# A change to a kernel

A Trainium2 kernel in Tile. Each change is traced through the code before it is run; then its result is given, and at the end why.

## The inputs

From the reference program:

~~~python
kernel_name = 'mk_conv_seq_d2_conv_nchw128_84f03d'
~~~

The reference program's inputs, by name, type and shape:

~~~text
x: float32 [4, 128, 64, 64]
L0_conv_norm_w: float32 [128]
L0_conv_norm_b: float32 [128]
L0_conv_qkv_w: float32 [384, 128]
L0_conv_qkv_b: float32 [384]
L0_conv_proj_w: float32 [128, 128]
L0_conv_proj_b: float32 [128]
L1_conv_w1: float32 [128, 128, 3, 3]
L1_conv_alpha1: float32 [1]
L1_conv_gamma1: float32 [128]
L1_conv_beta1: float32 [128]
L1_conv_w2: float32 [128, 128, 3, 3]
L1_conv_alpha2: float32 [1]
L1_conv_gamma2: float32 [128]
L1_conv_beta2: float32 [128]
~~~

## The kernel

This version passes the check below. Parts that the changes do not touch are left out, as marked.

~~~python
import math
from contextlib import ExitStack
import concourse.bass as bass
import concourse.tile as tile
from concourse import mybir
from concourse.masks import make_identity
from concourse._compat import with_exitstack
F32 = mybir.dt.float32
AF = mybir.ActivationFunctionType
ALU = mybir.AluOpType
AX = mybir.AxisListType
PSUM = bass.MemoryType.PSUM
P = 128
GROUP = 16
HEADS = 4
D = 32
TAPS = 9
FB = 512
EPS = 1e-5
QN, QP = -4.0, 3.0
SPLIT = 1.5 * 2.0**15
ROUND = 1.5 * 2.0**23
F32R = mybir.dt.float32r
I32 = mybir.dt.int32
LIMIT = 1e12
# ... lines 26 to 51 left out
def _fast(tc, x, norm_w, norm_b, qkv_wt, qkv_b, proj_wt, proj_b,
          w1, alpha1, gamma1, beta1, w2, alpha2, gamma2, beta2, out, outer):
    flag = outer.enter_context(tc.tile_pool(name="flag", bufs=1))
    cnt = flag.tile([1, 1], I32, name="cnt")
    with ExitStack() as ctx:
        ctx.enter_context(tc.manual_schedule())
        _fast_body(ctx, tc, x, norm_w, norm_b, qkv_wt, qkv_b, proj_wt, proj_b,
                   w1, alpha1, gamma1, beta1, w2, alpha2, gamma2, beta2, out, cnt)
    return tc.nc.values_load(cnt[0:1, 0:1], min_val=0, max_val=P)
def _fast_body(ctx, tc, x, norm_w, norm_b, qkv_wt, qkv_b, proj_wt, proj_b,
               w1, alpha1, gamma1, beta1, w2, alpha2, gamma2, beta2, out, cnt):
    nc = tc.nc
    B, C, H, W = x.shape
    assert C == P and W == 64
    N = H * W
    RB = FB // W
    NB = N // FB
    NK = N // P
    KB = FB // P
    SCALE = D ** -0.5
    PW = W + 2
    const = ctx.enter_context(tc.tile_pool(name="const", bufs=1))
    small = ctx.enter_context(tc.tile_pool(name="small", bufs=2))
    def column(v, name):
        t = const.tile([P, 1], F32, name=name)
        nc.gpsimd.dma_start(out=t, in_=v.rearrange("(c o) -> c o", o=1))
        return t
    gavg = const.tile([P, P], F32, name="gavg")
# ... lines 80 to 85 left out
    mhalf = const.tile([P, 1], F32, name="mhalf")
    nc.gpsimd.memset(mhalf, -0.5)
    ones = const.tile([P, D], F32, name="ones")
    nc.gpsimd.memset(ones, 1.0)
    worst = const.tile([P, FB // D], F32, name="worst")
    nc.gpsimd.memset(worst, 0.0)
    nw, nb = column(norm_w, "nw"), column(norm_b, "nb")
    wqkv = const.tile([P, 3 * P], F32, name="wqkv")
    nc.gpsimd.dma_start(out=wqkv, in_=qkv_wt)
    bkq = const.tile([P, 2], F32, name="bkq")
    nc.gpsimd.dma_start(out=bkq[:, 0:1], in_=qkv_b[P : 2 * P].rearrange("(c o) -> c o", o=1))
    nc.gpsimd.dma_start(out=bkq[:, 1:2], in_=qkv_b[0:P].rearrange("(c o) -> c o", o=1))
    bv = const.tile([P, P], F32, name="bv")
    nc.gpsimd.dma_start(out=bv, in_=qkv_b[2 * P : 3 * P].partition_broadcast(P))
    wp = const.tile([P, P], F32, name="wp")
# ... lines 101 to 104 left out
    def rsqrt_eps(var, name):
        r = small.tile([P, 1], F32, name=name, tag="rs")
        nc.vector.tensor_scalar(r, var, EPS, None, ALU.add)
        nc.gpsimd.tensor_tensor(r, r, mhalf, ALU.pow)
        return r
    dram = ctx.enter_context(tc.tile_pool(name="dram", bufs=1, space=bass.MemoryType.DRAM))
    wq = [const.tile([P, TAPS, P], F32R, name="wq0")]
    wqd = dram.tile([P, TAPS, P], F32, name="wqd")
    alpha_s = []
    gfac = 1.0 / math.sqrt(float(P * P * TAPS) * QP)
    def quant_tasks(pool):
        tasks = []
        for i, (w, alpha) in enumerate(((w1, alpha1), (w2, alpha2))):
            al = const.tile([P, 1], F32, name=f"al{i}")
            nc.gpsimd.dma_start(out=al, in_=alpha.partition_broadcast(P))
            t = {n: const.tile([P, 1], F32, name=f"{n}{i}")
                 for n in ("ag", "a_s", "a_c", "a_h", "a_l", "inv", "ninv")}
            alpha_s.append(t["a_s"])
            def scalars(al=al, t=t):
                nc.vector.tensor_scalar(t["ag"], al, gfac, None, ALU.mult)
                nc.vector.tensor_tensor(t["a_s"], al, t["ag"], ALU.subtract)
                nc.vector.tensor_tensor(t["a_s"], t["ag"], t["a_s"], ALU.add)
                nc.vector.tensor_scalar(t["a_c"], t["a_s"], 4097.0, None, ALU.mult)
                nc.vector.tensor_tensor(t["a_h"], t["a_c"], t["a_s"], ALU.subtract)
                nc.vector.tensor_tensor(t["a_h"], t["a_c"], t["a_h"], ALU.subtract)
                nc.vector.tensor_tensor(t["a_l"], t["a_s"], t["a_h"], ALU.subtract)
                nc.vector.reciprocal(t["inv"], t["a_s"])
                nc.vector.tensor_scalar(t["ninv"], t["inv"], -1.0, None, ALU.mult)
                yield
            tasks.append(scalars)
            for c in range(3):
                def taps(i=i, c=c, w=w, t=t):
                    tk, tq = (pool.tile([P, 2, FB], F32, name=f"t{n}{i}{c}", tag=n) for n in "kq")
# ... lines 138 to 165 left out
    kpool = ctx.enter_context(tc.tile_pool(name="kpool", bufs=NB + 1))
    pss = ctx.enter_context(tc.tile_pool(name="pss", bufs=3, space=PSUM))
    psa = ctx.enter_context(tc.tile_pool(name="psa", bufs=2, space=PSUM))
    y0 = [dram.tile([P, N], F32, name=f"y0_{b}") for b in range(B)]
    BR = 2 * RB
    KW = (BR + 2) * PW
    att = ExitStack()
    vpool = att.enter_context(tc.tile_pool(name="vpool", bufs=NB + 1))
    qpool = att.enter_context(tc.tile_pool(name="qpool", bufs=2))
    stage = att.enter_context(tc.tile_pool(name="stage", bufs=1))
    xpool = att.enter_context(tc.tile_pool(name="xpool", bufs=3))
    ppool = att.enter_context(tc.tile_pool(name="ppool", bufs=9))
    rpool = att.enter_context(tc.tile_pool(name="rpool", bufs=1))
    sums = att.enter_context(tc.tile_pool(name="sums", bufs=2))
    wpool = att.enter_context(tc.tile_pool(name="wpool", bufs=1))
    def stack_tile(name):
        return kpool.tile([P, KW], F32R, name=name, tag="k")
    def f32(t):
        return t.bitcast(F32)
    def x_chunk(b, j):
        return x[b].rearrange("c h w -> c (h w)")[:, j * FB : (j + 1) * FB]
    def load_x(b, j):
        t = xpool.tile([P, FB], F32, name=f"x{b}_{j}", tag="x")
        nc.sync.dma_start(out=t, in_=x_chunk(b, j))
        return t
    norm = {}
    def norm_parts(b, st):
        mv = small.tile([P, 2], F32, name=f"mv{b}", tag="mv")
        mean = small.tile([P, 1], F32, name=f"mean{b}", tag="mean")
        dv = small.tile([P, 1], F32, name=f"dv{b}", tag="dv")
        gm = {}
        def zero():
            nc.vector.bn_aggr(mv, st.rearrange("p j s -> p (j s)"))
        def one():
            gm[0] = psa.tile([P, FB], F32, name=f"gm{b}", tag="a")
            nc.tensor.matmul(gm[0][:, 0:1], gavg, mv[:, 0:1], start=True, stop=True)
        def two():
            nc.vector.tensor_tensor(dv, mv[:, 0:1], gm[0][:, 0:1], ALU.subtract)
            nc.vector.scalar_tensor_tensor(dv, dv, dv, mv[:, 1:2], ALU.mult, ALU.add)
            nc.vector.tensor_copy(mean, gm[0][:, 0:1])
        def three():
            gm[1] = psa.tile([P, FB], F32, name=f"gv{b}", tag="a")
            nc.tensor.matmul(gm[1][:, 0:1], gavg, dv, start=True, stop=True)
        def four():
            r = rsqrt_eps(gm[1][:, 0:1], f"gr{b}")
            a = small.tile([P, 1], F32, name=f"ga{b}", tag="ga")
            nc.vector.tensor_tensor(a, r, nw, ALU.mult)
            c = small.tile([P, 1], F32, name=f"gc{b}", tag="gc")
            nc.vector.scalar_tensor_tensor(c, mean, a, nb, ALU.mult, ALU.subtract)
            wn = wpool.tile([P, 3 * P], F32, name=f"wn{b}", tag="wn")
            nc.vector.tensor_scalar(wn, wqkv, a, None, ALU.mult)
            cb = wpool.tile([P, P], F32, name=f"cb{b}", tag="cb")
            nc.vector.tensor_copy(cb, c.to_broadcast([P, P]))
            norm[b] = [wn, c, cb]
        def five():
            wn, c, cb = norm[b]
            gm[2] = psa.tile([P, FB], F32, name=f"gb{b}", tag="a")
            nc.tensor.matmul(gm[2][:, 0:1], wqkv[:, P : 2 * P], c, start=True, stop=True)
            nc.tensor.matmul(gm[2][:, 1:2], wqkv[:, 0:P], c, start=True, stop=True)
        def six():
            b2 = wpool.tile([P, 2], F32, name=f"b2_{b}", tag="b2")
            nc.vector.tensor_tensor(b2, bkq, gm[2][:, 0:2], ALU.subtract)
            norm[b][1] = b2
        def five_v():
            gm[3] = psa.tile([P, FB], F32, name=f"gw{b}", tag="a")
            nc.tensor.matmul(gm[3][:, 0:P], norm[b][2], wqkv[:, 2 * P : 3 * P],
                             start=True, stop=True)
        def six_v():
            bvn = wpool.tile([P, P], F32, name=f"bvn{b}", tag="bvn")
            nc.vector.tensor_tensor(bvn, bv, gm[3][:, 0:P], ALU.subtract)
            norm[b][2] = bvn
# ... lines 237 to 239 left out
    def keep_warm(count):
        t = psa.tile([P, FB], F32, name=f"idle{count}", tag="a")
        for _ in range(count):
            nc.tensor.matmul(t[:, 0:P], gavg, gavg, start=True, stop=True)
    def banded(out, w, x):
        for c in range(HEADS):
            cs = slice(c * D, (c + 1) * D)
            nc.tensor.matmul(out[cs, :], w[:, cs], x, start=True, stop=True)
    def project_parts(b, j, xin, start=False):
        for u, n, shape in ((kd, "kd", [2, P, FB]), (qd, "qd", [2, P, FB]), (vd, "vd", [P, FB])):
            if (b, j) not in u:
                u[b, j] = dram.tile(shape, F32, name=f"{n}{b}_{j}")
        ps = {}
        def bank(what):
            if start and what != "v":
                t = pss.tile([P, 2, FB], F32, name=f"p{what}{b}_{j}", tag="s")
                return t[:, 0, :]
            return psa.tile([P, FB], F32, name=f"p{what}{b}_{j}", tag="a")
        def staged(n, what):
            if start:
                t = ppool.tile([P, HEADS, FB], F32, name=f"{what}st{b}_{j}", tag="p")[:, :n, :]
            else:
                tag = "kq"[j % 2] if what == "q" and b == 0 else what
                t = stage.tile([P, n, FB], F32, name=f"{what}st{b}_{j}", tag=tag)
            return t
        halves = [slice(i * FB // 2, (i + 1) * FB // 2) for i in range(2)]
        def mm(what, o, i):
            if i == 0:
                ps[what] = bank(what)
            cs = halves[i]
            banded(ps[what][:, cs], norm[b][0][:, o : o + P], xin()[:, cs])
        def parts(what, o, dst):
            t = staged(2, what)
            bias = norm[b][1][:, o : o + 1]
            hi, lo = (t[:, i, :].bitcast(F32R) for i in range(2))
            nc.scalar.activation(hi, ps[what], AF.Identity, bias=bias)
            nc.vector.scalar_tensor_tensor(lo, ps[what], bias, t[:, 0, :], ALU.add, ALU.subtract)
            if start and j == 0:
                direct(what, t)
            else:
                (nc.sync if start else nc.gpsimd).dma_start(out=dst[b, j].rearrange("s p n -> p s n"), in_=t)
        def mmv(i):
            if i == 0:
                ps["v"] = bank("v")
            for i in range(i * KB // 2, (i + 1) * KB // 2):
                banded(ps["v"][:, i * P : (i + 1) * P], xin()[:, i * P : (i + 1) * P],
                       norm[b][0][:, 2 * P : 3 * P])
        def evac_v():
            if b == 0:
                v = vs[b, j] = vpool.tile([P, KB, P], F32, name=f"v{b}_{j}", tag="v")
                v = v.rearrange("p i f -> p (i f)")
            else:
                v = staged(1, "v")[:, 0, :]
            nc.vector.tensor_tensor(v.rearrange("p (i f) -> p i f", f=P),
                                    ps["v"].rearrange("p (i f) -> p i f", f=P),
                                    norm[b][2].unsqueeze(1).to_broadcast([P, KB, P]), ALU.add)
            if b > 0:
                nc.gpsimd.dma_start(out=vd[b, j], in_=v)
        return dict(k=(lambda: mm("k", P, 0), lambda: mm("k", P, 1), lambda: parts("k", 0, kd)),
                    q=(lambda: mm("q", 0, 0), lambda: mm("q", 0, 1), lambda: parts("q", 1, qd)),
                    v=(lambda: mmv(0), lambda: mmv(1), evac_v))
    def k_tile(b, j):
        ks[b, j] = stack_tile(f"k{b}_{j}")[:, : 2 * FB].rearrange("p (g n) -> p g n", n=FB)
        return ks[b, j]
    def q_tile(b, j):
        qs[b, j] = qpool.tile([P, 2, 2, FB], F32R, name=f"q{b}_{j}", tag="q")
        return qs[b, j]
    def direct(what, t):
        u = k_tile(0, 0) if what == "k" else q_tile(0, 0)
        engines = (nc.sync, nc.gpsimd) if what == "k" else (nc.scalar, nc.sync, nc.gpsimd)
        for g in range(2):
            for c, s in enumerate((0, 2, 1, 3)):
                i, part = divmod(s, 2)
                h = 2 * g + i
                src = t[h * D : (h + 1) * D, :, :]
                eng = engines[(4 * g + c) % len(engines)]
                if what == "k":
                    eng.dma_start(out=f32(u)[s * D : (s + 1) * D, g, :], in_=src[:, part, :])
                else:
                    eng.dma_start(out=f32(u)[s * D : (s + 1) * D, g, :, :], in_=src)
    def load_k(b, j):
        k = k_tile(b, j)
        for s in range(4):
            i, part = divmod(s, 2)
            src = kd[b, j][part].rearrange("(g i d) n -> i d g n", i=2, d=D)
            nc.sync.dma_start(out=f32(k)[s * D : (s + 1) * D, :, :], in_=src[i])
    def load_v(b, j):
        v = vs[b, j] = vpool.tile([P, KB, P], F32, name=f"v{b}_{j}", tag="v")
        nc.sync.dma_start(out=v.rearrange("p i f -> p (i f)"), in_=vd[b, j])
    def load_q(b, j):
        q = q_tile(b, j)
        src = qd[b, j].rearrange("s (g i d) n -> i g d s n", i=2, d=D)
        for s in range(4):
            for g in range(2):
                nc.sync.dma_start(out=f32(q)[s * D : (s + 1) * D, g, :, :], in_=src[s // 2, g])
    blocks = [(b, qb) for b in range(B) for qb in range(NB)]
    pts, acc, rsum, msum = {}, {}, {}, {}
    MOVED = (4, 9, 14, 19, 24, 28)
    def scores(pair):
# ... lines 339 to 341 left out
        q, k = qs[b, qb], ks[b, kt // KB]
        c0 = (kt % KB) * P
        if half == 0:
            pts[step] = ppool.tile([P, HEADS, FB], F32, name=f"p{n}_{kt}", tag="p")
        s = pss.tile([P, 2, FB], F32, name=f"s{n}_{kt}_{half}", tag="s")
        for part in range(2):
            for i in range(2):
                r = slice(64 * i, 64 * (i + 1))
                nc.tensor.matmul(s[:, i, :], k[r, half, c0 : c0 + P], q[r, half, part, :],
                                 start=(part == 0), stop=(part == 1))
        nc.scalar.activation(pts[step][:, 2 * half : 2 * half + 2, :], s, AF.Exp, scale=SCALE)
    def weights(step, half):
        n, kt = divmod(step, NK)
        v = vs[blocks[n][0], kt // KB]
        pt = pts[step]
        if kt == 0 and half == 0:
            acc[n] = psa.tile([P, FB], F32, name=f"acc{n}", tag="a")
        cs = slice(half * FB // 2, (half + 1) * FB // 2)
        for h in range(HEADS):
            nc.tensor.matmul(acc[n][h * D : (h + 1) * D, cs], v[:, kt % KB, h * D : (h + 1) * D],
                             pt[:, h, cs], start=(kt == 0 and half == 0),
                             stop=(kt == NK - 1 and half == 1))
        if half == 0:
            return
        if kt in MOVED:
            if kt == MOVED[0]:
                msum[n] = rpool.tile([P, HEADS, FB], F32, name=f"rm{n}", tag="rm")
                nc.gpsimd.dma_start(out=msum[n], in_=pt)
            else:
                nc.gpsimd.dma_start(out=msum[n], in_=pt, accum_op=ALU.add)
        elif kt == 1:
            rsum[n] = sums.tile([P, HEADS, FB], F32, name=f"r{n}", tag="r")
# ... lines 374 to 376 left out
    def finish_parts(n):
        b, qb = blocks[n]
        av = rpool.tile([P, FB], F32, name=f"av{n}", tag="av")
        rc = rpool.tile([P, FB], F32, name=f"rc{n}", tag="rc")
        t = {}
        def copy():
            nc.scalar.copy(av, acc[n])
        def total(r, first, end, cs=slice(0, FB)):
            if "l" not in t:
                t["l"] = psa.tile([P, FB], F32, name=f"l{n}", tag="a")
            for h in range(HEADS):
                nc.tensor.matmul(t["l"][h * D : (h + 1) * D, cs], ones, r[:, h, cs],
                                 start=first, stop=end)
        def merge():
            nc.gpsimd.dma_start(out=rsum[n], in_=msum[n], accum_op=ALU.add)
        def evacuate():
            t["ls"] = stage.tile([P, FB], F32, name=f"ls{n}", tag="ls")
            nc.scalar.copy(t["ls"], t["l"])
        def sums(i):
            total(rsum[n], True, True, slice(i * FB // 2, (i + 1) * FB // 2))
            if i == 1:
                evacuate()
        def sums_at_once():
            total(msum[n], True, False)
            total(rsum[n], False, True)
            evacuate()
            for j in range(4):
                cs = slice(j * P, (j + 1) * P)
                nc.vector.reciprocal(rc[:, cs], t["ls"][:, cs])
            weigh()
        def bounds():
            most = [small.tile([P, 1], F32, name=f"most{i}") for i in range(2)]
            for u, m in zip((t["ls"], rc), most):
                nc.vector.tensor_reduce(m, u, AX.X, ALU.max)
                nc.vector.tensor_tensor(worst[:, 0:1], worst[:, 0:1], m, ALU.add)
        def spread():
            t["lq"] = rpool.tile([P, FB // D], F32, name=f"lq{n}", tag="lq")
            nc.sync.dma_start(out=t["lq"], in_=t["ls"][0:P:D, :])
        def invert():
            t["rq"] = rpool.tile([P, FB // D], F32, name=f"rq{n}", tag="rq")
            nc.vector.reciprocal(t["rq"], t["lq"])
            t["rd"] = dram.tile([HEADS, FB], F32, name=f"rd{n}")
            nc.sync.dma_start(out=t["rd"].rearrange("h (j c) -> (h j) c", c=FB // D), in_=t["rq"])
            nc.vector.tensor_tensor(worst, worst, t["lq"], ALU.add)
            nc.vector.tensor_tensor(worst, worst, t["rq"], ALU.add)
        def gather():
            nc.sync.dma_start(out=rc, in_=t["rd"].unsqueeze(1).to_broadcast([HEADS, D, FB]))
        def weigh():
            nc.vector.tensor_tensor(av, av, rc, ALU.mult)
        def residual():
            t["x"] = load_x(b, qb)
        def project():
            t["o"] = psa.tile([P, FB], F32, name=f"po{n}", tag="a")
            banded(t["o"], wp, av)
        def store():
            nc.vector.scalar_tensor_tensor(t["x"], t["o"], bp, t["x"], ALU.add, ALU.add)
            nc.gpsimd.dma_start(out=y0[b][:, qb * FB : (qb + 1) * FB], in_=t["x"])
        return dict(copy=copy, merge=merge, sums=sums, sums_at_once=sums_at_once, bounds=bounds,
                    spread=spread, invert=invert, gather=gather,
                    weigh=weigh, residual=residual, project=project, store=store)
    def band_tile(name):
        return stack_tile(name).rearrange("p (r w) -> p r w", w=PW)
    def border(t, g):
        nc.gpsimd.memset(f32(t)[:, :, 0:1], 0.0)
        nc.gpsimd.memset(f32(t)[:, :, W + 1 : W + 2], 0.0)
        r0, r1 = g * BR - 1, g * BR + BR + 1
        if r0 < 0:
            nc.gpsimd.memset(f32(t)[:, 0, 1 : 1 + W], 0.0)
        if r1 > H:
            nc.gpsimd.memset(f32(t)[:, BR + 1, 1 : 1 + W], 0.0)
        lo, hi = max(r0, 0), min(r1, H)
        return f32(t)[:, lo - r0 : hi - r0, 1 : 1 + W], lo, hi
    def split(t, name):
        hi, lo = band_tile(f"hi{name}"), band_tile(f"lo{name}")
        nc.vector.tensor_copy(hi, f32(t))
        nc.vector.tensor_tensor(lo, f32(t), f32(hi), ALU.subtract)
        return hi, lo
    raw, ready = {}, {}
    def load_band(b, g):
        raw[b, g] = t = band_tile(f"t0_{b}_{g}")
        inner, lo, hi = border(t, g)
        nc.sync.dma_start(out=inner, in_=y0[b].rearrange("p (h w) -> p h w", w=W)[:, lo:hi, :])
    def split_band(b, g):
        ready[0, b, g] = split(raw[b, g], f"0_{b}_{g}")
    halves = [ppool.tile([P, HEADS, FB], F32, name=f"xh{i}", tag="p") for i in range(2)]
    for j in range(NB):
        eng = (nc.sync, nc.scalar)[j % 2]
        eng.dma_start(out=halves[j // 4][:, j % 4, :], in_=x_chunk(0, j))
    table = const.tile([P, 1], F32, name="table")
    nc.scalar.activation(table, mhalf, AF.Exp)
    keep_warm(32)
    st = small.tile([P, NB, 6], F32, name="st0", tag="st")
    for j in range(NB):
        nc.vector.bn_stats(st[:, j, :], halves[j // 4][:, j % 4, :])
    zero, one, two, three, four, five, six, five_v, six_v = norm_parts(0, st)
    zero()
    one()
# ... lines 474 to 480 left out
    def first_chunk(j, what, start):
        return project_parts(0, j, lambda: halves[j // 4][:, j % 4, :], start)[what]
    def load_kv(b, j):
        load_k(b, j)
        load_v(b, j)
# ... lines 486 to 495 left out
    def fetch(b, j):
        xin[b, j] = load_x(b, j)
    def schedule(n, before):
        b, qb = blocks[n]
        todo = []
        ends = [p for p in range(2 * NK - 2) if (2 * n * NK + p) % 3 == 2]
        two = b + 1 < B and qb in ((3, 4, 5) if b == 0 else (2, 3))
        def at_half(p, f):
            todo.append((p, f))
        def add(kt, f):
            todo.append((2 * kt + 1, f))
        def visit(i, first, second, evacuate=None, split=True):
            at_half(ends[i], first)
            e = ends[i + 1 if split else i]
            at_half(e, second)
            if evacuate:
                at_half(e + 1, evacuate)
            return e
        if before:
            add(1, before["merge"])
            e = visit(5 if two or n == 1 else 6, lambda: before["sums"](0), lambda: before["sums"](1),
                      split=not two and n != 1)
            at_half(e + 2, before["spread"])
            at_half(e + 8, before["invert"])
# ... lines 520 to 524 left out
        if n + 1 < len(blocks):
            add(22 if n == 0 else 14, lambda: load_q(*blocks[n + 1]))
        if n == 0:
            for i, what, j in ((0, "k", 5), (2, "v", 4), (4, "k", 6), (6, "v", 5), (8, "k", 7),
                               (10, "q", 1), (12, "v", 6), (14, "v", 7)):
                visit(i, *first_chunk(j, what, False), split=False)
                if what == "k":
                    at_half(ends[i] + 5, lambda j=j: load_k(0, j))
# ... lines 533 to 535 left out
        if n == 1:
            for i, j in zip((1, 3, 8, 10, 12, 14), range(2, NB)):
                if j > 3:
                    at_half(ends[i - 5], lambda j=j: fetch(0, j))
                visit(i, *project_parts(0, j, lambda j=j: xin[0, j])["q"], split=False)
        qn = qb if b else qb - 1
        if b + 1 < B:
            if qn == 1:
                st = small.tile([P, NB, 6], F32, name=f"st{b + 1}", tag="st")
                for j in range(NB):
                    add(3 * j // 2, lambda j=j: fetch(b + 1, j))
                    add(3 * j // 2 + 3, lambda j=j: nc.vector.bn_stats(st[:, j, :], xin[b + 1, j]))
                late[b] = norm_parts(b + 1, st)
                add(15, late[b][0])
                for i in (0, 1):
# ... lines 551 to 557 left out
            if b == 0:
                chunks = {2: (), 3: (0, 1), 4: (2, 3), 5: (4, 5), 6: (6,), 7: (7,)}
            else:
                chunks = {1: (), 2: (0, 1), 3: (2, 3), 4: (4,), 5: (5,), 6: (6,), 7: (7,)}
            for i, j in enumerate(chunks.get(qb, ())):
                p = project_parts(b + 1, j, lambda j=j: xin[b + 1, j])
                if not two:
                    for what, i in dict(k=1, q=10, v=13).items():
                        visit(i, *p[what])
                    continue
                for what, e in (dict(k=3, q=7, v=9) if i == 0 else dict(k=11, q=13, v=15)).items():
                    visit(e, *p[what], split=False)
                if i == 1:
                    add(8, lambda j=j: fetch(b + 1, j))
# ... lines 572 to 582 left out
        elif 0 < b and qb == 0:
            for kt in (3, 12, 17, 22, 26) + ((29,) if b == 1 else ()):
                add(kt, lambda: next(pieces))
        if n == len(blocks) - 1:
# ... lines 587 to 591 left out
        return sorted(todo, key=lambda t: t[0])
    pieces = (piece for task in quant_tasks(stage) for piece in task())
    steps = len(blocks) * NK
    at = {"pair": 0, "half": 0}
    todo, parts = [], {}
    def side(p):
        while todo and todo[0][0] <= p:
            todo.pop(0)[1]()
    def run_scores(count):
        for _ in range(min(count, 2 * steps - at["pair"])):
            scores(at["pair"])
            at["pair"] += 1
    def run_weights(count):
        for _ in range(min(count, 2 * steps - at["half"])):
            n, p = divmod(at["half"], 2 * NK)
            if p == 0:
                assert not todo
                todo[:] = schedule(n, parts.get(n - 1))
            weights(*divmod(at["half"], 2))
            at["half"] += 1
            if p == 2 * NK - 3:
                parts[n] = finish_parts(n)
            if p == 2 * NK - 1:
                parts[n]["copy"]()
            else:
                side(p)
    run_scores(3)
    while at["half"] < 2 * steps:
        run_scores(3)
        run_weights(3)
    bandlist = [(b, g) for b in range(B) for g in range(H // BR)]
    def conv(parts, ps, j, w):
        hi, lo = parts
        r0 = j * RB
        n = 0
        for part in (hi, lo):
            for tap in range(TAPS):
                kh, kw = divmod(tap, 3)
                nc.tensor.matmul(ps.rearrange("p (r w) -> p r w", w=W), w[:, tap, :],
                                 part[:, r0 + kh : r0 + kh + RB, kw : kw + W],
                                 start=(n == 0), stop=(n == 2 * TAPS - 1))
                n += 1
    def conv_tile(i, b, g):
        return pss.tile([P, 2, FB], F32, name=f"c{i}_{b}_{g}", tag="s")
    early = [conv_tile(0, *bandlist[m]) for m in range(2)]
    last = parts[len(blocks) - 1]
    conv(ready[0, 0, 0], early[0][:, 0, :], 0, wq[0])
    last["residual"]()
    conv(ready[0, 0, 0], early[0][:, 1, :], 1, wq[0])
    split_band(*bandlist[2])
    load_band(*bandlist[3])
    last["sums_at_once"]()
    conv(ready[0, 0, 1], early[1][:, 0, :], 0, wq[0])
    conv(ready[0, 0, 1], early[1][:, 1, :], 1, wq[0])
    last["project"]()
    last["store"]()
    last["bounds"]()
    att.close()
    mid = ctx.enter_context(tc.tile_pool(name="mid", bufs=1))
    cv = [mid.tile([P, N], F32, name=f"cv{b}") for b in range(B)]
    raw_w = mid.tile([P, TAPS, P], F32, name="raw_w")
    wq.append(mid.tile([P, TAPS, P], F32R, name="wq1"))
    a_q, a_g, a_n = ([small.tile([P, 1], F32, name=f"{n}{i}") for i in range(2)]
                     for n in ("aq", "ag_", "an"))
    for i in range(2):
        nc.vector.tensor_tensor(a_q[i], alpha_s[i], alpha_s[i], ALU.mult)
        nc.vector.tensor_tensor(a_g[i], alpha_s[i], bn[i][0], ALU.mult)
        nc.vector.tensor_scalar(a_n[i], a_g[i], -1.0, None, ALU.mult)
    def batch_norm(i, st):
        mv = small.tile([P, 2], F32, name=f"bmv{i}", tag="mv")
        nc.vector.bn_aggr(mv, st)
        r = small.tile([P, 1], F32, name=f"br{i}", tag="rs")
        nc.vector.tensor_scalar(r, mv[:, 1:2], a_q[i], EPS, ALU.mult, ALU.add)
        nc.gpsimd.tensor_tensor(r, r, mhalf, ALU.pow)
        na = small.tile([P, 1], F32, name=f"bn{i}", tag="dv")
        nc.vector.tensor_tensor(na, r, a_n[i], ALU.mult)
        c = small.tile([P, 1], F32, name=f"bc{i}", tag="gc")
        nc.vector.scalar_tensor_tensor(c, mv[:, 0:1], na, bn[i][1], ALU.mult, ALU.add)
        a = small.tile([P, 1], F32, name=f"ba{i}", tag="ga")
        nc.vector.tensor_tensor(a, r, a_g[i], ALU.mult)
        return a, c
    def layer(i, prepare, done):
        st = mid.tile([P, B * NB, 6], F32, name=f"st{i}")
        end = mid.tile([P, 15], F32, name=f"end{i}")
        nc.gpsimd.memset(end[:, 0:1], float((B * NB - 2) * FB))
        for m, (b, g) in enumerate(bandlist[:-1]):
            ps = done[m] if m < len(done) else conv_tile(i, b, g)
            for j in range(2):
                if m >= len(done):
                    conv(ready[i, b, g], ps[:, j, :], j, wq[i])
            prepare(m)
            for j in range(2):
                c = 2 * g + j
                nc.vector.bn_stats(st[:, b * NB + c, :], ps[:, j, :])
                nc.scalar.copy(cv[b][:, c * FB : (c + 1) * FB], ps[:, j, :])
        nc.vector.bn_aggr(end[:, 1:3], st.rearrange("p j s -> p (j s)")[:, : 6 * B * NB - 12])
        nc.vector.tensor_scalar(end[:, 2:3], end[:, 2:3], float((B * NB - 2) * FB), None, ALU.mult)
        b, g = bandlist[-1]
        for j in range(2):
            ps = psa.tile([P, FB], F32, name=f"c{i}_last{j}", tag="a")
            conv(ready[i, b, g], ps, j, wq[i])
            c = 2 * g + j
            nc.vector.bn_stats(end[:, 3 + 6 * j : 9 + 6 * j], ps)
            nc.scalar.copy(cv[b][:, c * FB : (c + 1) * FB], ps)
        prepare(len(bandlist) - 1)
        keep_warm(10)
        return batch_norm(i, end)
    def count_bad():
        big = small.tile([P, 1], F32, name="big")
        nc.vector.tensor_reduce(big, worst, AX.X, ALU.max)
        bad = small.tile([P, 1], F32, name="bad")
        nc.vector.tensor_scalar(bad, big, LIMIT, None, ALU.is_gt)
        nbad = psa.tile([P, FB], F32, name="nbad", tag="a")
        nc.tensor.matmul(nbad[0:1, 0:1], bad, ones[:, 0:1], start=True, stop=True)
        nc.vector.tensor_copy(cnt, nbad[0:1, 0:1])
    def first(m):
        if m == 5:
            count_bad()
        if m == 2:
            nc.sync.dma_start(out=raw_w, in_=wqd)
        if m == 6:
            nc.vector.tensor_copy(wq[1], raw_w)
        if 0 < m < len(bandlist) - 3:
            load_band(*bandlist[m + 3])
        if m + 2 < len(bandlist) and m > 0:
            split_band(*bandlist[m + 2])
    a1, c1 = layer(0, first, early)
    def relu_rows(b, g, t, r0, r1):
        inner, lo, hi = t["inner"]
        a, e = max(r0 + g * BR - 1, lo), min(r1 + g * BR - 1, hi)
        nc.scalar.activation(inner[:, a - lo : e - lo, :],
                             cv[b].rearrange("p (h w) -> p h w", w=W)[:, a:e, :], AF.Relu,
                             bias=c1, scale=a1)
        nc.vector.tensor_copy(t["hi"][:, r0:r1, :], f32(t["t"])[:, r0:r1, :])
        nc.vector.tensor_tensor(t["lo"][:, r0:r1, :], f32(t["t"])[:, r0:r1, :],
                                f32(t["hi"])[:, r0:r1, :], ALU.subtract)
    def relu_band(b, g, pieces=((0, BR + 2),)):
        t = {n: band_tile(f"{n}1_{b}_{g}") for n in ("t", "hi", "lo")}
        t["inner"] = border(t["t"], g)
        for r0, r1 in pieces:
            relu_rows(b, g, t, r0, r1)
        ready[1, b, g] = t["hi"], t["lo"]
    b0, g0 = bandlist[0]
    t = {n: band_tile(f"{n}1_{b0}_{g0}") for n in ("t", "hi", "lo")}
    t["inner"] = border(t["t"], g0)
    hi_inner, lo_row, hi_row = border(t["hi"], g0)
    for r0, r1 in ((0, RB + 2), (RB + 2, BR + 2)):
        a, e = max(r0 + g0 * BR - 1, lo_row), min(r1 + g0 * BR - 1, hi_row)
        for dst in (hi_inner.bitcast(F32R), t["inner"][0]):
            nc.scalar.activation(dst[:, a - lo_row : e - lo_row, :],
                                 cv[b0].rearrange("p (h w) -> p h w", w=W)[:, a:e, :], AF.Relu,
                                 bias=c1, scale=a1)
        nc.vector.tensor_tensor(t["lo"][:, r0:r1, :], f32(t["t"])[:, r0:r1, :],
                                f32(t["hi"])[:, r0:r1, :], ALU.subtract)
    ready[1, b0, g0] = t["hi"], t["lo"]
    relu_band(*bandlist[1])
    HN = N // 4
    res = {}
    def load_res(b, i):
        if b < B - 1:
            t = mid.tile([P, HN], F32, name=f"res{b}_{i}")
        else:
            t = f32(stack_tile(f"res{b}_{i}"))[:, :HN]
        res[b, i] = t
        nc.sync.dma_start(out=t, in_=y0[b][:, i * HN : (i + 1) * HN])
    def second(m):
        if m + 2 < len(bandlist):
            relu_band(*bandlist[m + 2])
        if m < 4 * B - 4:
            load_res(m // 4, m % 4)
# ... lines 762 to 764 left out
    for b in range(B):
        for j in range(4):
            for p in range(2 if b == j == 0 else 1):
                n = HN // 2 if b == j == 0 else HN
                y = res[b, j][:, p * n : (p + 1) * n]
                cs = slice(j * HN + p * n, j * HN + (p + 1) * n)
                nc.vector.scalar_tensor_tensor(y, cv[b][:, cs], a2, y, ALU.mult, ALU.add)
                nc.scalar.activation(y, y, AF.Relu, bias=c2)
                eng = nc.sync if j % 2 == 0 else nc.scalar
                eng.dma_start(out=out[b].rearrange("c h w -> c (h w)")[:, cs], in_=y)
@with_exitstack
def _general(
    ctx: ExitStack,
    tc: tile.TileContext,
    x: bass.AP,
# ... lines 780 to 794 left out
):
    nc = tc.nc
    B, C, H, W = x.shape
    assert C == P and W == 64
    N = H * W
    RB = FB // W
    NB = N // FB
    NK = N // P
    SCALE = D ** -0.5
    const = ctx.enter_context(tc.tile_pool(name="const", bufs=1))
    small = ctx.enter_context(tc.tile_pool(name="small", bufs=2))
    xp = [const.tile([P, H + 2, W + 2], F32, name=f"xp{b}") for b in range(B)]
    def rows(t, r, n):
        return t[:, 1 + r : 1 + r + n, 1 : 1 + W]
    def zero_border(eng, t):
        eng.memset(t[:, 0, :], 0.0)
        eng.memset(t[:, H + 1, :], 0.0)
        eng.memset(t[:, 1 : H + 1, 0:1], 0.0)
        eng.memset(t[:, 1 : H + 1, W + 1 : W + 2], 0.0)
    Q = H // 4
    for b in range(B):
        for j in range(4):
            eng = nc.sync if b or j % 2 == 0 else nc.scalar
            eng.dma_start(out=rows(xp[b], j * Q, Q), in_=x[b, :, j * Q : (j + 1) * Q, :])
    def column(v, name):
        t = const.tile([P, 1], F32, name=name)
        nc.gpsimd.dma_start(out=t, in_=v.rearrange("(c o) -> c o", o=1))
        return t
    ident = const.tile([P, P], F32, name="ident")
    make_identity(nc, ident)
    gavg = const.tile([P, P], F32, name="gavg")
# ... lines 826 to 831 left out
    mhalf = const.tile([P, 1], F32, name="mhalf")
    nc.gpsimd.memset(mhalf, -0.5)
    wqk = const.tile([P, 2, 2, 2, 64], F32, name="wqk")
    nc.gpsimd.memset(wqk, 0.0)
    bqk = const.tile([P, 2, 2], F32, name="bqk")
# ... lines 837 to 851 left out
    wv = const.tile([P, P], F32, name="wv")
    nc.gpsimd.dma_start(out=wv, in_=qkv_wt[:, 2 * P : 3 * P])
    bv = const.tile([P, P], F32, name="bv")
    nc.gpsimd.dma_start(out=bv, in_=qkv_b[2 * P : 3 * P].partition_broadcast(P))
    wp = const.tile([P, P], F32, name="wp")
# ... lines 857 to 862 left out
    def rsqrt_eps(var, name):
        r = small.tile([P, 1], F32, name=name, tag="rs")
        nc.vector.tensor_scalar(r, var, EPS, None, ALU.add)
        nc.gpsimd.tensor_tensor(r, r, mhalf, ALU.pow)
        return r
    wq = [const.tile([P, TAPS, P], F32, name=f"wq{i}") for i in range(2)]
    gfac = 1.0 / math.sqrt(float(P * P * TAPS) * QP)
    with tc.tile_pool(name="quant", bufs=1) as qp:
        for i, (w, alpha) in enumerate(((w1, alpha1), (w2, alpha2))):
            wr = qp.tile([P, TAPS, P], F32, name=f"wr{i}", tag="wr", bufs=2)
            nc.scalar.dma_start(out=wr, in_=w)
            al = small.tile([P, 1], F32, name=f"al{i}")
            nc.gpsimd.dma_start(out=al, in_=alpha.partition_broadcast(P))
            ag = small.tile([P, 1], F32, name=f"ag{i}")
            nc.vector.tensor_scalar(ag, al, gfac, None, ALU.mult)
            a_s = small.tile([P, 1], F32, name=f"a_s{i}")
            nc.vector.tensor_tensor(a_s, al, ag, ALU.subtract)
            nc.vector.tensor_tensor(a_s, ag, a_s, ALU.add)
            a_c = small.tile([P, 1], F32, name=f"a_c{i}")
            nc.vector.tensor_scalar(a_c, a_s, 4097.0, None, ALU.mult)
            a_h = small.tile([P, 1], F32, name=f"a_h{i}")
            nc.vector.tensor_tensor(a_h, a_c, a_s, ALU.subtract)
            nc.vector.tensor_tensor(a_h, a_c, a_h, ALU.subtract)
            a_l = small.tile([P, 1], F32, name=f"a_l{i}")
            nc.vector.tensor_tensor(a_l, a_s, a_h, ALU.subtract)
            inv = small.tile([P, 1], F32, name=f"inv{i}")
            nc.vector.reciprocal(inv, a_s)
            ninv = small.tile([P, 1], F32, name=f"ninv{i}")
            nc.vector.tensor_scalar(ninv, inv, -1.0, None, ALU.mult)
            q0 = qp.tile([P, TAPS, P], F32, name=f"q0{i}", tag="q0")
            nc.vector.tensor_scalar(q0, wr, inv, -8.0, ALU.mult, ALU.max)
            nc.vector.tensor_scalar(q0, q0, 8.0, None, ALU.min)
            qh = qp.tile([P, TAPS, P], F32, name=f"qh{i}", tag="qh")
            nc.vector.tensor_scalar(qh, q0, SPLIT, None, ALU.add)
            nc.vector.tensor_scalar(qh, qh, SPLIT, None, ALU.subtract)
            ql = qp.tile([P, TAPS, P], F32, name=f"ql{i}", tag="ql")
            nc.vector.tensor_tensor(ql, q0, qh, ALU.subtract)
            nc.vector.scalar_tensor_tensor(wr, qh, a_h, wr, ALU.mult, ALU.subtract)
            nc.vector.scalar_tensor_tensor(wr, qh, a_l, wr, ALU.mult, ALU.add)
            nc.vector.scalar_tensor_tensor(wr, ql, a_h, wr, ALU.mult, ALU.add)
# ... lines 903 to 905 left out
            nc.vector.tensor_scalar(q0, q0, ROUND, None, ALU.add)
            nc.vector.tensor_scalar(wq[i], q0, ROUND, a_s, ALU.subtract, ALU.mult)
    with ExitStack() as att:
        big = att.enter_context(tc.tile_pool(name="big", bufs=1))
        pex = att.enter_context(tc.tile_pool(name="pex", bufs=2))
        ps1 = att.enter_context(tc.tile_pool(name="ps1", bufs=1, space=PSUM))
        ps2 = att.enter_context(tc.tile_pool(name="ps2", bufs=2, space=PSUM))
        psa = att.enter_context(tc.tile_pool(name="psa", bufs=2, space=PSUM))
        va = big.tile([P, NK, 2, 3 * D], F32, name="va")
        nc.gpsimd.memset(va[:, :, :, D : 2 * D], 1.0)
        xn, qk = {}, {}
        def group_norm(b):
            st = small.tile([P, NB, 6], F32, name=f"st{b}", tag="st")
            for j in range(NB):
                nc.vector.bn_stats(st[:, j, :], rows(xp[b], j * RB, RB))
            mv = small.tile([P, 2], F32, name=f"mv{b}", tag="mv")
            nc.vector.bn_aggr(mv, st.rearrange("p j s -> p (j s)"))
            gm = psa.tile([P, FB], F32, name=f"gm{b}", tag="acc")
            nc.tensor.matmul(gm[:, 0:1], gavg, mv[:, 0:1], start=True, stop=True)
            mean = small.tile([P, 1], F32, name=f"mean{b}", tag="mean")
            nc.vector.tensor_copy(mean, gm[:, 0:1])
            dv = small.tile([P, 1], F32, name=f"dv{b}", tag="dv")
            nc.vector.tensor_tensor(dv, mv[:, 0:1], mean, ALU.subtract)
            nc.vector.tensor_tensor(dv, dv, dv, ALU.mult)
            nc.vector.tensor_tensor(dv, dv, mv[:, 1:2], ALU.add)
            gv = psa.tile([P, FB], F32, name=f"gv{b}", tag="acc")
            nc.tensor.matmul(gv[:, 0:1], gavg, dv, start=True, stop=True)
            r = rsqrt_eps(gv[:, 0:1], f"gr{b}")
            a = small.tile([P, 1], F32, name=f"ga{b}", tag="ga")
            nc.vector.tensor_tensor(a, r, nw, ALU.mult)
            c = small.tile([P, 1], F32, name=f"gc{b}", tag="gc")
            nc.vector.tensor_tensor(c, mean, a, ALU.mult)
            nc.vector.tensor_tensor(c, nb, c, ALU.subtract)
            xn[b] = big.tile([P, N], F32, name=f"xn{b}", tag="xn")
            for j in range(4):
# ... lines 941 to 945 left out
        def project_qk(b, pr):
            for t in range(2):
                dst = big.tile([P, N], F32, name=f"qk{t}_{b}_{pr}", tag=f"qk{t}{pr}")
                qk[b, pr, t] = dst
                for j in range(NB // 2):
                    ps = ps2.tile([P, 2, FB], F32, name=f"pqk{b}_{pr}_{t}_{j}", tag="s2")
# ... lines 952 to 964 left out
        def project_v(b):
            for g in range(NK // 4):
                ps = psa.tile([P, 4, P], F32, name=f"pv{b}_{g}", tag="acc")
# ... lines 968 to 980 left out
        def max_step(blk, s):
# ... lines 982 to 984 left out
            if s == 0:
                maxima[blk] = small.tile([P, 4, 2], F32, name=f"nmx{b}_{qb}_{pr}", tag="nmx")
            if kb == 0:
                maxima["part"] = small.tile([P, 2, NB], F32, name=f"mx{b}_{qb}_{pr}_{i}", tag="mx")
            mx = maxima["part"]
            ps = ps1.tile([P, 2, FB], F32, name=f"s1_{b}_{qb}_{pr}_{s}", tag="s1")
# ... lines 991 to 1001 left out
            if s == 4 * NB - 1:
                nmx = maxima.pop(blk)
                pm = psa.tile([P, FB], F32, name=f"pm{b}_{qb}_{pr}", tag="acc")
# ... lines 1005 to 1012 left out
        def exp_step(blk, kt):
            b, qb, pr = blk
            q, k = qk[b, pr, 0], qk[b, pr, 1]
            ps = ps2.tile([P, 2, FB], F32, name=f"s2_{b}_{qb}_{pr}_{kt}", tag="s2")
# ... lines 1017 to 1023 left out
            pt = pex.tile([P, 2, FB], F32, name=f"p_{b}_{qb}_{pr}_{kt}", tag="pt")
            nc.scalar.activation(pt, ps, AF.Exp, scale=SCALE)
            return pt
        def av_step(blk, kt, pt, acc):
            for h in range(2):
                nc.tensor.matmul(
                    acc[h * 64 : (h + 1) * 64, :],
                    va[:, kt, blk[2], h * D : h * D + 2 * D],
                    pt[:, h, :],
                    start=(kt == 0), stop=(kt == NK - 1),
                )
        attn = {}
        def finish(blk, acc):
            b, qb, pr = blk
            if pr == 0:
                attn[b, qb] = pex.tile([P, FB], F32, name=f"at{b}_{qb}", tag="at")
            at = attn[b, qb]
            av = pex.tile([P, FB], F32, name=f"av{b}_{qb}_{pr}", tag="av", bufs=1)
            nc.scalar.copy(av, acc)
            rc = pex.tile([P, FB], F32, name=f"rc{b}_{qb}_{pr}", tag="rc", bufs=1)
            def normalize(h, j):
                cs = slice(j * P, (j + 1) * P)
                vs, ss = (slice(0, D), slice(D, 2 * D)) if h == 0 else (slice(96, 128), slice(64, 96))
                nc.vector.reciprocal(rc[vs, cs], av[ss, cs])
                o = pr * 64 + h * D
                nc.vector.tensor_tensor(at[o : o + D, cs], av[vs, cs], rc[vs, cs], ALU.mult)
            def project():
                ps = psa.tile([P, FB], F32, name=f"po{b}_{qb}", tag="acc")
                nc.tensor.matmul(ps, wp, at, start=True, stop=True)
                xr = rows(xp[b], qb * RB, RB)
                nc.vector.scalar_tensor_tensor(
                    xr, ps.rearrange("p (r w) -> p r w", w=W), bp, xr, ALU.add, ALU.add)
# ... lines 1056 to 1067 left out
        for n, blk in enumerate(blocks):
# ... lines 1069 to 1073 left out
            acc = psa.tile([P, FB], F32, name=f"acc{n}", tag="acc")
# ... lines 1075 to 1092 left out
    mid = ctx.enter_context(tc.tile_pool(name="mid", bufs=1))
    outs = ctx.enter_context(tc.tile_pool(name="outs", bufs=3))
    psc = ctx.enter_context(tc.tile_pool(name="psc", bufs=6, space=PSUM))
    hp = [mid.tile([P, H + 2, W + 2], F32, name=f"hp{b}") for b in range(B)]
    for b in range(B):
        zero_border(nc.gpsimd, hp[b])
    def conv(b, j, src, w):
        ps = psc.tile([P, RB, W], F32, name="cv", tag="cv")
        for tap in range(TAPS):
            kh, kw = divmod(tap, 3)
            nc.tensor.matmul(ps, w[:, tap, :], src[:, j * RB + kh : j * RB + kh + RB, kw : kw + W],
                             start=(tap == 0), stop=(tap == TAPS - 1))
        return ps
    def batch_norm(i, st):
        mv = small.tile([P, 2], F32, name=f"bmv{i}", tag="mv")
        nc.vector.bn_aggr(mv, st.rearrange("p j s -> p (j s)"))
        r = rsqrt_eps(mv[:, 1:2], f"br{i}")
        a = small.tile([P, 1], F32, name=f"ba{i}", tag="ga")
        nc.vector.tensor_tensor(a, r, bn[i][0], ALU.mult)
        c = small.tile([P, 1], F32, name=f"bc{i}", tag="gc")
        nc.vector.tensor_tensor(c, mv[:, 0:1], a, ALU.mult)
        nc.vector.tensor_tensor(c, bn[i][1], c, ALU.subtract)
        return a, c
    st = mid.tile([P, B * NB, 6], F32, name="st1")
# ... lines 1117 to 1127 left out
    st = mid.tile([P, B * NB, 6], F32, name="st2")
# ... lines 1129 to 1135 left out
    for b in range(B):
        for j in range(4):
            y = outs.tile([P, Q, W], F32, name=f"y{b}_{j}", tag="y")
# ... lines 1139 to 1142 left out
_INS = ["x", "L0_conv_norm_w", "L0_conv_norm_b", "L0_conv_qkv_w", "L0_conv_qkv_b", "L0_conv_proj_w",
        "L0_conv_proj_b", "L1_conv_w1", "L1_conv_alpha1", "L1_conv_gamma1", "L1_conv_beta1",
        "L1_conv_w2", "L1_conv_alpha2", "L1_conv_gamma2", "L1_conv_beta2"]
_OUTS = [((4, 128, 64, 64), "float32")]
def kernel(**inputs):
# ... lines 1148 to 1154 left out
    for name in _INS:
# ... lines 1156 to 1162 left out
        args.append(nc.dram_tensor(f"in_{name}_dram", a.shape, _mybir.dt.from_np(a.dtype), kind="ExternalInput").ap())
    for i, (shape, dtype) in enumerate(_OUTS):
        dt = _mybir.dt.from_np(_np.dtype(dtype))
        args.append(nc.dram_tensor(f"out_{i}_dram", shape, dt, kind="ExternalOutput").ap())
# ... lines 1167 to 1172 left out
~~~

## The check

Each version is built for the chip and then run in the instruction-level simulator with its race detector on. The run must end, and the outputs must be finite and agree with the reference within bounds. A version can fail by a data race, a semaphore race, a deadlock, NaN or inf, wrong values, a read of memory that it has not written, or a refusal by the build. The simulator fills memory that was never written with NaN and refuses most reads of bytes that still belong to an earlier tile. Tile gives a tile its slot at its first write; tiles of one tag take their slots in the order in which the code first writes them, while other ready work may be reordered; a deadlock over slots is found when the kernel is built. The race detector takes semaphore waits and drains, with what follows from them, as order. Queue order serves between TensorE's matmuls and transposes, except in the row-tile case below; on another engine it does not order a compute instruction's write after an earlier compute instruction's read, whatever the distance. It also counts as data races, when nothing orders them, two engines on one PSUM bank and 32-partition quadrant, reads included; two matmuls from different row tiles of one tiling mode into one bank and quadrant; and two Pool instructions in which different Q7 cores both read or both write the same 16 partitions, the cores being counted from each operand's start partition. A wait on an engine's compute instruction covers its earlier compute instructions. Most reads of SBUF or PSUM bytes last written under another tensor's name are refused, padding included.

## Change 1, to the kernel above

~~~diff
--- before.py
+++ after.py
@@ -452,12 +452,30 @@
         nc.vector.tensor_tensor(lo, f32(t), f32(hi), ALU.subtract)
         return hi, lo
     raw, ready = {}, {}
+    bandlist = [(b, g) for b in range(B) for g in range(H // BR)]
+    BY_TWO = (set((3, 5, 7, 9, 11, 13)), set((2, 4, 6, 8, 10, 12, 14)))
+    def mixed(t, name):
+        t = f32(t)
+        outer, inner = (stack_tile(f"{n}{name}")[:, : BR * PW].rearrange("p (r w) -> p r w", w=PW)
+                        for n in ("vo", "vi"))
+        nc.vector.tensor_tensor(f32(outer), t[:, 0:BR, :], t[:, 2 : BR + 2, :], ALU.subtract)
+        odd, even = t[:, 1 : BR + 1 : 2, :], t[:, 2 : BR + 2 : 2, :]
+        nc.vector.tensor_tensor(f32(inner)[:, : BR // 2, :], odd, even, ALU.add)
+        nc.vector.tensor_tensor(f32(inner)[:, BR // 2 :, :], even, odd, ALU.subtract)
+        up = [upper.tile([P, BR, PW], F32R, name=f"u{n}{name}", tag="u") for n in "oi"]
+        for u, v in zip(up, (outer, inner)):
+            nc.scalar.copy(u, f32(v))
+        for u, v in zip(up, (outer, inner)):
+            nc.vector.tensor_tensor(v, f32(v), f32(u), ALU.subtract)
+        return [(o[:, 0::2, :], i[:, : BR // 2, :], i[:, BR // 2 :, :], o[:, 1::2, :])
+                for o, i in (up, (outer, inner))]
     def load_band(b, g):
         raw[b, g] = t = band_tile(f"t0_{b}_{g}")
         inner, lo, hi = border(t, g)
         nc.sync.dma_start(out=inner, in_=y0[b].rearrange("p (h w) -> p h w", w=W)[:, lo:hi, :])
     def split_band(b, g):
-        ready[0, b, g] = split(raw[b, g], f"0_{b}_{g}")
+        way = mixed if bandlist.index((b, g)) in BY_TWO[0] else split
+        ready[0, b, g] = way(raw[b, g], f"0_{b}_{g}")
     halves = [ppool.tile([P, HEADS, FB], F32, name=f"xh{i}", tag="p") for i in range(2)]
     for j in range(NB):
         eng = (nc.sync, nc.scalar)[j % 2]
@@ -619,7 +637,6 @@
     while at["half"] < 2 * steps:
         run_scores(3)
         run_weights(3)
-    bandlist = [(b, g) for b in range(B) for g in range(H // BR)]
     def conv(parts, ps, j, w):
         hi, lo = parts
         r0 = j * RB
@@ -651,6 +668,36 @@
     cv = [mid.tile([P, N], F32, name=f"cv{b}") for b in range(B)]
     raw_w = mid.tile([P, TAPS, P], F32, name="raw_w")
     wq.append(mid.tile([P, TAPS, P], F32R, name="wq1"))
+    upper = ctx.enter_context(tc.tile_pool(name="upper", bufs=4))
+    between = ctx.enter_context(tc.tile_pool(name="between", bufs=2))
+    wmix = [mid.tile([P, 2, 3, P], F32R, name=f"wmix{i}") for i in range(2)]
+    def mix_weights(i):
+        g0, g1, g2 = (f32(wq[i])[:, 3 * k : 3 * k + 3, :] for k in range(3))
+        h = between.tile([P, FB], F32, name=f"wsum{i}", tag="b")[:, : 3 * P]
+        h = h.rearrange("p (t o) -> p t o", o=P)
+        nc.vector.tensor_tensor(h, g0, g2, ALU.add)
+        nc.vector.tensor_scalar(h, h, 0.5, None, ALU.mult)
+        for k, f in enumerate((0.5, -0.5)):
+            nc.vector.scalar_tensor_tensor(wmix[i][:, k, :, :], g1, f, h, ALU.mult, ALU.add)
+    def conv_by_two(parts, a, c, i):
+        for m, ps, w in ((1, a[0], wmix[i][:, 0, :, :]), (2, a[1], wmix[i][:, 1, :, :]),
+                         (0, c[0], wq[i][:, 0:3, :]), (3, c[1], wq[i][:, 6:9, :])):
+            n = 0
+            for part in parts:
+                for kw in range(3):
+                    nc.tensor.matmul(ps.rearrange("p (r w) -> p r w", w=W), w[:, kw, :],
+                                     part[m][:, :, kw : kw + W], start=(n == 0), stop=(n == 5))
+                    n += 1
+    def rows_of_two(a, c, y, name):
+        t = between.tile([P, FB], F32, name=f"b{name}", tag="b")
+        nc.scalar.copy(t, a[1])
+        even, odd = (y.rearrange("p (r e w) -> p r e w", e=2, w=W)[:, :, e, :] for e in range(2))
+        t, a0, c0, c1 = (u.rearrange("p (r w) -> p r w", w=W) for u in (t, a[0], *c))
+        nc.vector.tensor_tensor(even, t, a0, ALU.add)
+        nc.vector.tensor_tensor(odd, a0, t, ALU.subtract)
+        nc.vector.tensor_tensor(even, even, c0, ALU.add)
+        nc.vector.tensor_tensor(odd, odd, c1, ALU.subtract)
+    mix_weights(0)
     a_q, a_g, a_n = ([small.tile([P, 1], F32, name=f"{n}{i}") for i in range(2)]
                      for n in ("aq", "ag_", "an"))
     for i in range(2):
@@ -675,6 +722,21 @@
         end = mid.tile([P, 15], F32, name=f"end{i}")
         nc.gpsimd.memset(end[:, 0:1], float((B * NB - 2) * FB))
         for m, (b, g) in enumerate(bandlist[:-1]):
+            if m in BY_TWO[i]:
+                a = conv_tile(i, b, g)
+                a = [a[:, j, :] for j in range(2)]
+                if sorted(BY_TWO[i]).index(m) % 2:
+                    c = [psa.tile([P, FB], F32, name=f"c{i}_{b}_{g}{j}", tag="a") for j in "xy"]
+                else:
+                    c = pss.tile([P, 2, FB], F32, name=f"c{i}_{b}_{g}z", tag="s")
+                    c = [c[:, j, :] for j in range(2)]
+                conv_by_two(ready[i, b, g], a, c, i)
+                prepare(m)
+                y = cv[b][:, 2 * g * FB : (2 * g + 2) * FB]
+                rows_of_two(a, c, y, f"{i}_{b}_{g}")
+                for j in range(2):
+                    nc.vector.bn_stats(st[:, b * NB + 2 * g + j, :], y[:, j * FB : (j + 1) * FB])
+                continue
             ps = done[m] if m < len(done) else conv_tile(i, b, g)
             for j in range(2):
                 if m >= len(done):
@@ -711,6 +773,8 @@
             nc.sync.dma_start(out=raw_w, in_=wqd)
         if m == 6:
             nc.vector.tensor_copy(wq[1], raw_w)
+        if m == 7:
+            mix_weights(1)
         if 0 < m < len(bandlist) - 3:
             load_band(*bandlist[m + 3])
         if m + 2 < len(bandlist) and m > 0:
@@ -726,6 +790,13 @@
         nc.vector.tensor_tensor(t["lo"][:, r0:r1, :], f32(t["t"])[:, r0:r1, :],
                                 f32(t["hi"])[:, r0:r1, :], ALU.subtract)
     def relu_band(b, g, pieces=((0, BR + 2),)):
+        if bandlist.index((b, g)) in BY_TWO[1]:
+            t = band_tile(f"t1_{b}_{g}")
+            inner, lo, hi = border(t, g)
+            nc.scalar.activation(inner, cv[b].rearrange("p (h w) -> p h w", w=W)[:, lo:hi, :],
+                                 AF.Relu, bias=c1, scale=a1)
+            ready[1, b, g] = mixed(t, f"1_{b}_{g}")
+            return
         t = {n: band_tile(f"{n}1_{b}_{g}") for n in ("t", "hi", "lo")}
         t["inner"] = border(t["t"], g)
         for r0, r1 in pieces:
~~~

### Trace

1. Hunks in order.
- Hunk 1: `bandlist` moves up. `BY_TWO` and `mixed` are new; `mixed` takes two `stack_tile` slots (tag "k") and two `upper` slots (tag "u"). `split_band` picks `mixed` or `split`.
- Hunk 2: the old `bandlist` line goes.
- Hunk 3: pools `upper` (4) and `between` (2), tiles `wmix`, functions `mix_weights`, `conv_by_two`, `rows_of_two`, and a call `mix_weights(0)`.
- Hunk 4: `layer` gains a branch using `pss` tag "s" and, for every second such band, two `psa` tiles of tag "a".
- Hunk 5: `mix_weights(1)` at `m == 7`.
- Hunk 6: `relu_band` gains a mixed path.

2. Is the row algebra right? BR = 16, and the band has 18 rows. `outer` row r is t[r]-t[r+2]. For pair q, the even rows give d0-d2 and the odd rows give d1-d3. `odd` is rows 1,3..15 and `even` is rows 2,4..16, so `inner` holds d1+d2 in rows 0-7 and d2-d1 in rows 8-15. The tuple is (d0-d2, d1+d2, d2-d1, d1-d3). The weights are g0 for 0, h+g1/2 for 1, h-g1/2 for 2 and g2 for 3, with h=(g0+g2)/2. Output even = m1+m2+m0 and odd = m1-m2-m3. `rows_of_two` computes t+a0+c0 and a0-t-c1 with t=m2, a0=m1. These match for q=0, q=3 and q=7 (row 17 = d3, the last row of the band).

3. Precision: `alpha_s` enters only through `a_q` and `a_g`, which suggests integer weights in `wq` (the quantizing lines are partly left out). Half sums of integers from -4 to 3 are short binary numbers, so rounding to F32R should keep them. `mixed` writes `f32(outer)` at full width, rounds into `u`, then stores the remainder in `v`. No loss beyond that of `split`.

4. Are the new reads covered by writes? `t` has its borders from `border` and its inner rows from the DMA or the activation. `vo` and `vi` are views of 1056 elements, fully written (inner rows 0-7 and 8-15), and reads stay inside them. `wsum` is written and read over 384 columns. `wmix` slots 0 and 1 are both written. `wq[1]` is written at m=6, mixed at m=7. Closed.

5. Is `upper` defined when needed? Before `att.close()` only `split_band(*bandlist[2])` is printed. Index 2 is not in `BY_TWO[0]`, and bands 0 and 1 are not either. The first mixed band is 3, in `first(1)`, after the pools open. Band 15, consumed by `conv` as hi/lo, is in neither set.

6. Space. Attention-phase pools, printed part: vpool 18432, qpool 16384, stage 12288, xpool 6144, ppool 73728, rpool 12416, sums 16384, wpool 2592; sum 158368. After it: cv 65536, raw_w and wq1 9216, wmix 6144, st 1536, end 128, res 49152, upper 16896, between 4096; sum 152704. Both sit on the same const, small and kpool. The later phase is 5664 bytes below a phase that already builds, so it fits.

7. Operand legality. `rows_of_two` has one PSUM input per VectorE instruction (a0, c0 or c1), and the Trainium skill's PSUM page permits one. `t` is an SBUF copy made on ScalarE. Outputs are fp32 in SBUF. Each matmul output is 8×64 = 512 fp32, one bank, and each group has its own bank with start only at n=0, so no other group's bits are cleared.

8. kpool slots. `split` used t, hi, lo; `mixed` uses t, vo, vi: three per band, nine slots, same lifetimes. `upper`: mixed bands are every second one, two tiles each, so four slots cover band m and band m+2. In addition `prepare(m)` follows the convolution of m in the code. No cycle here.

9. PSUM slots in the new branch. `pss` has 3 slots and `psa` has 2. Sorted `BY_TWO[0]` is 3,5,7,9,11,13.
- m=3: position 0, so c is one `pss` tile; with a, two of three "s" slots. `prepare(3)` takes no PSUM.
- m=5: position 1, odd, so `c = [psa.tile(...tag="a") for j in "xy"]`: both "a" slots.
- m=13: position 5, again both "a" slots; `prepare(13)` takes none.

10. What does `prepare(5)` do while both "a" slots are held? `first` opens with `if m == 5: count_bad()`. That calls `nbad = psa.tile([P, FB], F32, name="nbad", tag="a")`, and its first write is `nc.tensor.matmul(nbad[0:1, 0:1], bad, ...)`. Slots of tag "a" at that point: c x and c y, first written by `conv_by_two(ready[i, b, g], a, c, i)` just before. Their only readers are `tensor_tensor(even, even, c0, ...)` and `tensor_tensor(odd, odd, c1, ...)` in `rows_of_two`, called after `prepare(m)`.

11. Could either slot free early? The matmul of `nbad` needs the release of c x, which needs the VectorE read in `rows_of_two`. VectorE has `nc.vector.tensor_copy(cnt, nbad[0:1, 0:1])` earlier in code order, waiting for that matmul. The chain is: matmul waits for the c0 read, the c0 read stands behind the copy to `cnt`, and the copy waits for the matmul. The body runs under `tc.manual_schedule()`, whose name and whose hand-placed interleaving point to code order. Without it, a scheduler could move `rows_of_two` ahead, since it does not depend on `nbad`. That is the one escape. Before the change, band 5 used only `pss`, so "a" was free.

12. Remaining places. In layer 1, `BY_TWO[1]` puts c in `psa` at m=4, 8 and 12. `second` prints no PSUM use. `c{i}_last{j}` and `keep_warm` come after all readers. cv rows of band m are written after `relu_band` of m+1 and m+2 are issued, and Tile tracks those accesses. The cnt tile keeps its sole writer.

13. Weighing: algebra, space and coverage hold. The fault is at band 5 of layer 0: three live tiles on a two-slot tag, with the release behind the waiter in code order. It is met on every run in code order and should surface when slots are assigned at build. Forecast: deadlock over the "a" slots.

Verdict before the run: it deadlocks (chance of passing: 8 in 100).

### Result

The version deadlocked.

~~~text
DeadlockException: Deadlock detected!
Tile nbad_26691 (needed by I-26692, InstMatmult from kernel.py::767) is waiting for a slot of tag 'a' of pool 'psa' (bufs=2); all of that tag's slots are held by c0_1_1x_26661, c0_1_1y_26662.
If the tiles on a line above must be live at the same time, raise bufs= for their tag or give some of them another tag.
  line 1238, in kernel: with _tile.TileContext(nc) as tc:
~~~

## Why change 1 failed

Another version passed the same check. Against the failing version (the hunks that bear on the fault; 4 others are left out):

~~~diff
--- before.py
+++ after.py
@@ -767,13 +767,14 @@
         nc.tensor.matmul(nbad[0:1, 0:1], bad, ones[:, 0:1], start=True, stop=True)
         nc.vector.tensor_copy(cnt, nbad[0:1, 0:1])
     def first(m):
+        if m == 4:
+            count_bad()
         if m == 5:
-            count_bad()
-        if m == 2:
-            nc.sync.dma_start(out=raw_w, in_=wqd)
+            raw["w"] = f32(stack_tile("raw_w"))[:, : TAPS * P].rearrange("p (t o) -> p t o", o=P)
+            nc.sync.dma_start(out=raw["w"], in_=wqd)
         if m == 6:
-            nc.vector.tensor_copy(wq[1], raw_w)
-        if m == 7:
+            nc.vector.tensor_copy(wq[1], raw["w"])
+        if m == 14:
             mix_weights(1)
         if 0 < m < len(bandlist) - 3:
             load_band(*bandlist[m + 3])
~~~

The rule comes from the message and the code: `psa` has `bufs=2`, and tag "a" gives a third tile a slot only after one of the first two is released. In layer 0, `m == 5` is band (1, 1) and sits at odd position 1 of the sorted `BY_TWO[0]`. So `c = [psa.tile(...tag="a") for j in "xy"]` takes both slots, first written by `conv_by_two`. Their only readers are the last two `tensor_tensor` calls of `rows_of_two`, which the code places after `prepare(m)`.

`prepare(5)` is `first(5)`, which calls `count_bad()`. Its tile `nbad` is also tag "a", first written by the matmul I-26692 that the message names; the holders named are c0_1_1x and c0_1_1y. The matmul waits for reads that come behind it in code order, under `tc.manual_schedule()`. In the kernel before the change band 5 used only `pss`, so "a" was free at that call.

The repair moves the call to `if m == 4`. Band 4 takes the plain path with one `pss` tile, and band 3 before it took its `c` from `pss`. That removes the overlap, so it is a cure. The `stack_tile` slot for `raw["w"]`, its load moved from `m == 2` to `m == 5` and `mix_weights(1)` moved from `m == 7` to `m == 14` do not bear on this message.

On a chip. The build stops while the instructions are being ordered, so no program exists and nothing reaches a chip.

The trace in hindsight. Steps 9 to 11 decided it: both "a" slots held over `prepare(5)`, a third tile inside it, and the readers behind it. The message names exactly those three tiles. At least one step is false. Step 3 said "No loss beyond that of `split`", but `mixed` first forms `outer` and both halves of `inner` by fp32 adds and subtracts, each of which rounds, while `split` takes the values of `t` as they are. Step 3's integer weights rested on left-out quantizing lines. The result settles step 11's doubt whether the scheduler would move `rows_of_two` ahead: it did not. The values and the other slots of the failing version were not run.

To carry over. When a branch begins to hold every slot of a PSUM tag across a callback, list what each call of that callback allocates under the same tag, one-off calls such as `count_bad()` included, and check whether the releasing reads come before or after it.
